# A change to a kernel

A Trainium2 kernel in raw Bass. Each change is traced through the code before it is run; then its result is given, and at the end why.

## The inputs

From the reference program:

~~~python
kernel_name = 'mk_prb_d1_jaxref_r4_59cea6'
~~~

The reference program's inputs, by name, type and shape:

~~~text
L0_attn_x: float32 [2, 2048, 512]
L0_attn_q1_w: float32 [512, 512]
L0_attn_k1_w: float32 [512, 512]
L0_attn_q2_w: float32 [512, 512]
L0_attn_k2_w: float32 [512, 512]
L0_attn_v_w: float32 [512, 512]
L0_attn_o_w: float32 [512, 512]
L0_attn_lambda_param: float32 [16]
L0_ffn_Wr: float32 [512, 32]
L0_ffn_Wg: float32 [32, 512, 352]
L0_ffn_Wu: float32 [32, 512, 352]
L0_ffn_Wd: float32 [32, 352, 512]
L0_ffn_Wsg: float32 [512, 1408]
L0_ffn_Wsu: float32 [512, 1408]
L0_ffn_Wsd: float32 [1408, 512]
L0_ffn_Wse: float32 [512, 1]
~~~

## The kernel

This version passes the check below. Parts that the changes do not touch are left out, as marked.

~~~python
from contextlib import ExitStack
import concourse.bass as bass
from concourse import mybir
ALU = mybir.AluOpType
ACT = mybir.ActivationFunctionType
F32 = mybir.dt.float32
F32R = mybir.dt.float32r
BF16 = mybir.dt.bfloat16
I32 = mybir.dt.int32
U32 = mybir.dt.uint32
AX_X = mybir.AxisListType.X
P = 128
B, S, D = 2, 2048, 512
H, DH = 16, 32
T = B * S
KT = D // P
BLK = 512
NBLK = T // BLK
BPB = S // BLK
TPB = BLK // P
HEADS = B * H
ITERS = HEADS * BPB
E, TOPK, CAP = 32, 4, 64
F, FS = 352, 1408
FN = -(-F // P)
F0 = [min(f * P, F - P) for f in range(FN)]
FPAD = FN * P - F
FSN = FS // P
ROW = D + 16
C_TOK, C_W, C_E = D, D + 1, D + 1 + TOPK
LN_EPS = 1e-5
FAR = 1.0e6
Q_SCALE = float(DH) ** -0.5
NG = 4 * KT
NGV = NG + TPB
def allocators(nc, ctx, stage):
    def sb(name, shape, dt=F32):
        return ctx.enter_context(nc.sbuf_tensor(f"{stage}_{name}", shape, dt))
    def ps(name, shape, dt=F32):
        return ctx.enter_context(nc.psum_tensor(f"{stage}_{name}", shape, dt))
    def sem(name):
        return ctx.enter_context(nc.semaphore(f"{stage}_{name}"))
    return sb, ps, sem
def stand(eng, passed):
    eng.sem_inc(passed, 1)
def linker(eng, order, per_round):
    done = [0]
    def link(ins, i):
        done[0] = done[0] % per_round + 1
        ins.then_inc(order, 1)
        eng.wait_ge(order, i * per_round + done[0])
    return link
def project(nc, x, w_dram, wr_dram, xe, xnt_d, qd, kd, vd, gate_d):
    with ExitStack() as ctx:
        sb, ps, sem = allocators(nc, ctx, "project")
        passed = sem("passed")
        NW = 5
        w = sb("w", [P, NW, KT, D])
        wr = sb("wr", [P, KT, E + 1])
        xin = sb("xin", [P, TPB, D])
        xn = sb("xn", [P, TPB, ROW])
        xnT = sb("xnT", [P, KT, BLK])
        ident = sb("ident", [P, P])
        before = sb("before", [P, P], BF16)
        ones = sb("ones", [P, P], BF16)
        e_iota = sb("e_iota", [P, E])
# ... lines 67 to 85 left out
        gate = sb("gate", [P, NBLK * TPB])
# ... lines 87 to 96 left out
        hi = sb("hi", [P, 2, BLK], F32R)
        lo = sb("lo", [P, 2, BLK], F32R)
        vout = sb("vout", [P, 2, D])
        p_turn = [ps(f"p_turn{j}", [P, KT, P]) for j in range(2)]
        p_proj = [ps(f"p_proj{j}", [P, BLK]) for j in range(4)]
        p_lg = ps("p_lg", [P, TPB, P])
        p_pos = ps("p_pos", [P, TPB, P])
        weights_in, consts, iotas, blank_ready, blank_out = map(sem, ("weights_in", "consts", "iotas", "blank_ready", "blank_out"))
        x_free, x_in, eps_ready, var_ready, std_ready = map(sem, ("x_free", "x_in", "eps_ready", "var_ready", "std_ready"))
        xn_ready, turned, xnT_ready, xnT_out, logits = map(sem, ("xn_ready", "turned", "xnT_ready", "xnT_out", "logits"))
        top_ready, ex_ready, mask_ready, pos_ready, idx_ready = map(sem, ("top_ready", "ex_ready", "mask_ready", "pos_ready", "idx_ready"))
        sent, proj_done, hi_ready, lo_ready, v_ready = map(sem, ("sent", "proj_done", "hi_ready", "lo_ready", "v_ready"))
# ... lines 109 to 112 left out
        @block.sync
        def _(sp):
            for n in range(NW):
                sp.dma_start(w[:, n, :, :], w_dram[n].rearrange("(k p) n -> p k n", p=P)).then_inc(weights_in, 16)
            sp.dma_start(wr[:, :, :], wr_dram.rearrange("(k p) n -> p k n", p=P)).then_inc(weights_in, 16)
            with sp.Fori(0, B) as b:
                with sp.Fori(0, BPB) as c:
                    blk = b * BPB + c
                    for n in range(NG):
                        m, ft = n // KT, n % KT
                        for part, stage, ready in ((0, hi, hi_ready), (1, lo, lo_ready)):
                            sp.wait_ge(ready, blk * NG + n + 1)
                            src = stage[:, n % 2, :].bitcast(F32)
                            if m % 2 == 0:
# ... lines 127 to 143 left out
        def _(pool):
# ... lines 145 to 169 left out
            with pool.Fori(0, NBLK) as i:
                pool.wait_ge(x_free, i + 1)
                pool.dma_start(xin[:, :, :], x[bass.ds(i * BLK, BLK), :].rearrange("(t p) d -> p t d", p=P)).then_inc(x_in, 16)
                pool.wait_ge(idx_ready, i + 1)
                stand(pool, passed)
                for t in range(TPB):
                    for k in range(TOPK):
                        pool.indirect_dma_start(xe, bass.IndirectOffsetOnAxis(idx[:, t, k:k + 1], 0), xn[:, t, :], None,
                                                bounds_check=E * CAP - 1, oob_is_err=False).then_inc(sent, 16)
            pool.wait_ge(sent, NBLK * TPB * TOPK * 16)
        @block.tensor
        def _(pe):
            pe.wait_ge(consts, 5)
            pe.wait_ge(weights_in, (NW + 1) * 16)
            with pe.Fori(0, NBLK) as i:
                pe.wait_ge(xn_ready, i + 1)
                for t in range(TPB):
                    if t >= 2:
                        pe.wait_ge(xnT_ready, i * TPB + t - 1)
                    for k in range(KT):
                        last = pe.transpose(p_turn[t % 2][:, k, :], xn[:, t, k * P:(k + 1) * P], ident[:, :])
                    last.then_inc(turned, 1)
                pe.wait_ge(xnT_ready, i * TPB + TPB)
                for t in range(TPB):
                    for k in range(KT):
                        last = pe.matmul(p_lg[:, t, 0:E + 1], xnT[:, k, t * P:(t + 1) * P], wr[:, k, :],
                                         start=(k == 0), stop=(k == KT - 1))
                last.then_inc(logits, 1)
                for n in range(NGV):
                    if n >= 4:
                        pe.wait_ge(lo_ready, i * NG + n - 3)
                    for k in range(KT):
                        if n < NG:
                            lhs, rhs = w[:, n // KT, k, (n % KT) * P:(n % KT + 1) * P], xnT[:, k, :]
                        else:
                            lhs, rhs = xnT[:, k, (n - NG) * P:(n - NG + 1) * P], w[:, 4, k, :]
                        last = pe.matmul(p_proj[n % 4][:, :], lhs, rhs, start=(k == 0), stop=(k == KT - 1))
                    last.then_inc(proj_done, 1)
                    if n == 5:
                        pe.wait_ge(mask_ready, i + 1)
                        for t in range(TPB):
                            pe.matmul(p_pos[:, t, 0:E], before[:, :], mask[:, t, :], start=True, stop=False)
                            for t2 in range(t):
                                pe.matmul(p_pos[:, t, 0:E], ones[:, :], mask[:, t2, :], start=False, stop=False)
                            last = pe.matmul(p_pos[:, t, 0:E], ones[:, :], carry_b[:, :], start=False, stop=True)
                        last.then_inc(pos_ready, 1)
        @block.scalar
        def _(act):
            act.sem_inc(out_slot[0], 32)
            act.sem_inc(out_slot[1], 32)
            act.sem_inc(v_slot[0], 16)
            act.sem_inc(v_slot[1], 16)
            act.sem_inc(xnT_out, 16)
            def std_of(i):
                act.wait_ge(var_ready, i + 1)
                act.activation(std[:, :], mv[:, :, 1], ACT.Sqrt, bias=eps[:, 0:1]).then_inc(std_ready, 1)
            def a_block(i, more):
                for t in range(TPB):
                    act.wait_ge(turned, i * TPB + t + 1)
                    if t == 0:
                        act.wait_ge(xnT_out, i * 16 + 16)
                    act.activation(xnT[:, :, t * P:(t + 1) * P], p_turn[t % 2][:, :, :], ACT.Copy).then_inc(xnT_ready, 1)
                act.wait_ge(xnT_ready, i * TPB + TPB)
                act.dma_start(xnt_d[bass.ds(i, 1), :, :, :].rearrange("o p k t -> (o p) k t"), xnT[:, :, :]).then_inc(xnT_out, 16)
                act.wait_ge(top_ready, i + 1)
                for t in range(TPB):
                    act.activation(ex[:, t, :], top[:, t, 0:TOPK], ACT.Exp, bias=ntop[:, t:t + 1],
                                   accum_out=exs[:, t:t + 1]).then_inc(ex_ready, 1)
                act.activation(se_e[:, :], lg[:, :, E], ACT.Exp, scale=-1.0).then_inc(ex_ready, 1)
                for n in range(NGV):
                    act.wait_ge(proj_done, i * NGV + n + 1)
                    if n < NG:
                        act.wait_ge(out_slot[n % 2], (i * (NG // 2) + n // 2) * 32 + 32)
                        act.activation(hi[:, n % 2, :], p_proj[n % 4][:, :], ACT.Copy,
                                       scale=Q_SCALE if (n // KT) % 2 == 0 else 1.0).then_inc(hi_ready, 1)
                    else:
                        v = n - NG
                        act.wait_ge(v_slot[v % 2], (i * (TPB // 2) + v // 2) * 16 + 16)
                        act.activation(vout[:, v % 2, :], p_proj[n % 4][:, :], ACT.Copy).then_inc(v_ready, 1)
                    if more and n == 9:
                        std_of(i + 1)
            act.wait_ge(eps_ready, 2)
            std_of(0)
            with act.Fori(0, NBLK - 1) as i:
                a_block(i, True)
            a_block(NBLK - 1, False)
            act.wait_ge(xnT_out, NBLK * 16 + 16)
        @block.vector
        def _(dve):
            dve.memset(eps[:, :], LN_EPS).then_inc(eps_ready, 1)
# ... lines 260 to 265 left out
            def norm(i):
                dve.wait_ge(x_in, i * 16 + 16)
                for t in range(TPB):
                    nlink(dve.bn_stats(stats[:, t, :], xin[:, t, :]), i)
                stand(dve, passed)
                for t in range(TPB):
                    last = dve.bn_aggr(mv[:, t, :], stats[:, t, :])
                last.then_inc(var_ready, 1)
                dve.wait_ge(std_ready, i + 1)
                nlink(dve.reciprocal(rstd[:, :], std[:, :]), i)
                dve.wait_ge(var_ready, i + 1)
                if not isinstance(i, int) or i:
                    dve.wait_ge(sent, i * (TPB * TOPK * 16))
                for t in range(TPB):
                    last = dve.tensor_scalar(xn[:, t, 0:D], xin[:, t, :], mv[:, t, 0:1], rstd[:, t:t + 1], ALU.subtract, ALU.mult)
                last.then_inc(xn_ready, 1)
                dve.tensor_copy(xn[:, :, C_TOK], tok_f[:, :]).then_inc(x_free, 1)
            def route(i):
                dve.wait_ge(logits, i + 1)
                rlink(dve.tensor_copy(lg[:, :, :], p_lg[:, :, 0:E + 1]), i)
                stand(dve, passed)
                for t in range(TPB):
                    last = dve.max(top[:, t, :], lg[:, t, 0:E])
                rlink(last, i)
                stand(dve, passed)
                for t in range(TPB):
                    last = dve.max_index(topi[:, t, :], top[:, t, :], lg[:, t, 0:E])
                rlink(last, i)
                dve.tensor_scalar(ntop[:, :], top[:, :, 0], -1.0, None, ALU.mult).then_inc(top_ready, 1)
                rlink(dve.tensor_copy(xn[:, :, C_E:C_E + TOPK], topi[:, :, 0:TOPK]), i)
                rlink(dve.tensor_tensor(eq[:, :, :, :],
                                        e_iota[:, :].rearrange("p (a b e) -> p a b e", a=1, b=1).broadcast_to([P, TPB, TOPK, E]),
                                        xn[:, :, C_E:C_E + TOPK].rearrange("p t (k a) -> p t k a", a=1).broadcast_to([P, TPB, TOPK, E]),
                                        ALU.is_equal), i)
                with nc.allow_low_precision(reason="0 or 1"):
                    rlink(dve.tensor_reduce(mask[:, :, :], eq[:, :, :, :].rearrange("p t k e -> p t e k"), AX_X, ALU.add), i)
                dve.tensor_reduce(blk_n[:, :], mask[:, :, :].rearrange("p t e -> p e t"), AX_X, ALU.add).then_inc(mask_ready, 1)
                dve.wait_ge(ex_ready, i * (TPB + 1) + TPB + 1)
                rlink(dve.reciprocal(exr[:, :], exs[:, :]), i)
                rlink(dve.tensor_tensor(xn[:, :, C_W:C_W + TOPK], ex[:, :, :],
                                        exr[:, :].rearrange("p (t a) -> p t a", a=1).broadcast_to([P, TPB, TOPK]), ALU.mult), i)
                rlink(dve.tensor_scalar(se_e[:, :], se_e[:, :], 1.0, None, ALU.add), i)
                dve.reciprocal(gate[:, bass.ds(i * TPB, TPB)], se_e[:, :]).then_inc(gate_ready, 1)
# ... lines 309 to 323 left out
            def split(i, ns):
                for n in ns:
                    dve.wait_ge(hi_ready, i * NG + n + 1)
                    dve.scalar_tensor_tensor(lo[:, n % 2, :], p_proj[n % 4][:, :], Q_SCALE if (n // KT) % 2 == 0 else 1.0,
                                             hi[:, n % 2, :].bitcast(F32), ALU.mult, ALU.subtract).then_inc(lo_ready, 1)
            def v_block(i, more):
                route(i)
                split(i, range(0, 6))
                place(i)
                split(i, range(6, 9))
                if more:
                    norm(i + 1)
                split(i, range(9, NG))
            norm(0)
            with dve.Fori(0, NBLK - 1) as i:
                v_block(i, True)
            v_block(NBLK - 1, False)
            dve.wait_ge(idx_ready, NBLK)
HALF = S // 2
TILES = ITERS * TPB
PAIRS = TILES // 2
HUGE = 3.0e38
TURN, MEET, MET, LEAVE = 3, 5, 6, 7
DVE_READS = [(t, 0) for t in range(0, TPB, 2)]
ACT_READS = [(t, n) for t in range(TPB) for n in range(4) if (t, n) not in DVE_READS]
# ... lines 349 to 353 left out
def attend(nc, qd, kd, vd, lam, od):
    with ExitStack() as ctx:
        sb, ps, sem = allocators(nc, ctx, "attend")
        passed = sem("passed")
# ... lines 358 to 519 left out
        def _(act):
            def read(i, t, n):
                act.wait_ge(turned, (i * 4 + t) * 4 + n + 1)
                act.activation(aT[t // 2][:, 4 * n:4 * n + 4, (t % 2) * P:(t % 2 + 1) * P], p_t[n % 2][:, :, :], ACT.Copy)\
                   .then_inc(read_act, 1)
            def exp(i, t, m):
                act.wait_ge(lifted, (i * 4 + t) * 4 + 2 * m + 2)
                act.activation(p[t][m][:, :], p[t][m][:, :], ACT.Exp, bias=nmax[:, t, m:m + 1], scale=-1.0,
                               accum_out=sums[:, t, m:m + 1]).then_inc(expd, 1)
            def step(i, t):
                here, last, old, met = (tile_of(i, t, b) for b in (0, 1, TURN, MET))
                if last:
                    exp(*last, 1)
                if old:
                    if (old[1], 0) in ACT_READS:
                        read(*old, 0)
                    read(*old, 1)
                if here:
                    exp(i, t, 0)
                if old:
                    read(*old, 2)
                    read(*old, 3)
                if t % 2 == 0 and met:
                    act.wait_ge(av_done, met[0] * 2 + met[1] // 2 + 1)
                    act.activation(o_sb[:, :], p_o[:, :], ACT.Copy).then_inc(o_read, 1)
            act.sem_inc(o_read, 1)
            run(act, step)
# ... lines 547 to 599 left out
        def _(pool):
# ... lines 601 to 613 left out
            def scale(i, h, t):
# ... lines 615 to 624 left out
                pool.wait_ge(coefs, 3 * n + 3)
                pool.tensor_tensor(p[t][0][:, g1], p[t][0][:, g1], p[t][1][:, g1], ALU.add).then_inc(scaled, 1)
                pool.tensor_tensor(p[t][1][:, g23], p[t][1][:, g23], coef[:, 0:1].broadcast_to([P, HALF]), ALU.mult).then_inc(scaled, 1)
            with pool.Fori(0, B) as b:
                with pool.Fori(0, H) as h:
# ... lines 630 to 632 left out
def shared(nc, xnt_d, gate_d, wsg, wsu, wsd, acc):
    with ExitStack() as ctx:
        sb, ps, sem = allocators(nc, ctx, "shared")
        wg = sb("wg", [P, KT, FS])
        wu = sb("wu", [P, KT, FS])
        wd = sb("wd", [P, FSN, D])
        gate = sb("gate3", [P, NBLK * TPB])
        gcol = sb("gcol", [P, TPB])
        xT = sb("xT", [P, KT, BLK])
        th = sb("th", [P, 2, BLK])
        gg = sb("gg", [P, 2, BLK])
        hT = sb("hT", [P, FSN, BLK])
        y = sb("y", [P, 2, D])
        zero = sb("zero", [CAP, D])
        p_g = [ps(f"p_g{j}", [P, BLK]) for j in range(2)]
        p_u = [ps(f"p_u{j}", [P, BLK]) for j in range(2)]
        p_y = [ps(f"p_y{j}", [P, D]) for j in range(2)]
        wg_in, wu_in, wd_in, gate_in, x_in, zeroed, zero_out = map(
            sem, ("wg_in", "wu_in", "wd_in", "gate_in", "xT_in", "zeroed", "zero_out"))
        g_done, u_done, th_ready, gg_ready, h_ready, y_done, gcol_ready, y_ready = map(
            sem, ("g_done", "u_done", "th_ready", "gg_ready", "h_ready", "y_done", "gcol_ready", "y_ready"))
        y_slot = [sem(f"y_slot{j}") for j in range(2)]
        block = ctx.enter_context(nc.Block())
        @block.sync
        def _(sp):
            def load(i):
                sp.dma_start(xT[:, :, :], xnt_d[bass.ds(i, 1), :, :, :].rearrange("o p k t -> (o p) k t")).then_inc(x_in, 16)
            def store(i):
                for t in range(TPB):
                    sp.wait_ge(y_ready, i * TPB + t + 3)
                    sp.dma_start(acc[bass.ds(i * BLK + t * P, P), :], y[:, t % 2, :]).then_inc(y_slot[t % 2], 16)
            sp.dma_start(wg[:, :, :], wsg.rearrange("(k p) n -> p k n", p=P)).then_inc(wg_in, 16)
            sp.dma_start(wu[:, :, :], wsu.rearrange("(k p) n -> p k n", p=P)).then_inc(wu_in, 16)
            load(0)
            sp.dma_start(wd[:, :, :], wsd.rearrange("(k p) n -> p k n", p=P)).then_inc(wd_in, 16)
            sp.dma_start(gate[:, :], gate_d).then_inc(gate_in, 16)
            sp.wait_ge(zeroed, 1)
            sp.dma_start(acc[T:T + CAP, :], zero[:, :]).then_inc(zero_out, 16)
            with sp.Fori(1, NBLK) as i:
                sp.wait_ge(u_done, i * FSN)
                load(i)
                store(i - 1)
            store(NBLK - 1)
            sp.wait_ge(zero_out, 16)
            for j in range(2):
                sp.wait_ge(y_slot[j], NBLK * TPB // 2 * 16 + 16)
        @block.gpsimd
        def _(pool):
            pool.memset(zero[:, :], 0.0).then_inc(zeroed, 1)
        @block.tensor
        def _(pe):
            pe.wait_ge(wg_in, 16)
            pe.wait_ge(wu_in, 16)
            pe.wait_ge(wd_in, 16)
            with pe.Fori(0, NBLK) as i:
                pe.wait_ge(x_in, i * 16 + 16)
                for f in range(FSN):
                    if f >= 2:
                        pe.wait_ge(h_ready, i * FSN + f - 1)
                    for w, p, done in ((wg, p_g, g_done), (wu, p_u, u_done)):
                        for k in range(KT):
                            last = pe.matmul(p[f % 2][:, :], w[:, k, f * P:(f + 1) * P], xT[:, k, :], start=(k == 0), stop=(k == KT - 1))
                        last.then_inc(done, 1)
                pe.wait_ge(h_ready, i * FSN + FSN)
                for t in range(TPB):
                    pe.wait_ge(y_ready, i * TPB + t + 1)
                    for f in range(FSN):
                        last = pe.matmul(p_y[t % 2][:, :], hT[:, f, t * P:(t + 1) * P], wd[:, f, :], start=(f == 0), stop=(f == FSN - 1))
                    last.then_inc(y_done, 1)
        @block.scalar
        def _(act):
            act.sem_inc(y_ready, 2)
            act.sem_inc(y_slot[0], 16)
            act.sem_inc(y_slot[1], 16)
            with act.Fori(0, NBLK) as i:
                for f in range(FSN):
                    act.wait_ge(g_done, i * FSN + f + 1)
                    act.activation(th[:, f % 2, :], p_g[f % 2][:, :], ACT.Tanh, scale=0.5).then_inc(th_ready, 1)
                act.wait_ge(gcol_ready, i + 1)
                for t in range(TPB):
                    act.wait_ge(y_done, i * TPB + t + 1)
                    act.wait_ge(y_slot[t % 2], (i * 2 + t // 2) * 16 + 16)
                    act.activation(y[:, t % 2, :], p_y[t % 2][:, :], ACT.Copy, scale=gcol[:, t:t + 1]).then_inc(y_ready, 1)
        @block.vector
        def _(dve):
            dve.wait_ge(gate_in, 16)
            with dve.Fori(0, NBLK) as i:
                for f in range(FSN):
                    dve.wait_ge(th_ready, i * FSN + f + 1)
                    dve.scalar_tensor_tensor(gg[:, f % 2, :], th[:, f % 2, :], 1.0, p_g[f % 2][:, :], ALU.add, ALU.mult)\
                       .then_inc(gg_ready, 1)
                    dve.wait_ge(gg_ready, i * FSN + f + 1)
                    dve.wait_ge(u_done, i * FSN + f + 1)
                    dve.scalar_tensor_tensor(hT[:, f, :], gg[:, f % 2, :], 0.5, p_u[f % 2][:, :], ALU.mult, ALU.mult)\
                       .then_inc(h_ready, 1)
                dve.wait_ge(y_ready, i * TPB + 2)
                dve.tensor_copy(gcol[:, :], gate[:, bass.ds(i * TPB, TPB)]).then_inc(gcol_ready, 1)
def experts(nc, xe, wge, wue, wde, acc):
    with ExitStack() as ctx:
        sb, ps, sem = allocators(nc, ctx, "experts")
        passed = sem("passed")
        wg = [sb(f"ewg{j}", [P, KT, F]) for j in range(2)]
        wu = [sb(f"ewu{j}", [P, KT, F]) for j in range(2)]
        wd = [sb(f"ewd{j}", [P, FN, D]) for j in range(2)]
        rows = [sb(f"rows{j}", [CAP, ROW]) for j in range(2)]
        xT = sb("exT", [P, KT, CAP])
        th = sb("eth", [P, FN, CAP])
        gg = sb("egg", [P, FN, CAP])
        hT = [sb(f"ehT{j}", [P, FN, CAP]) for j in range(2)]
# ... lines 742 to 748 left out
        p_g = ps("ep_g", [P, FN, CAP])
        p_u = ps("ep_u", [P, FN, CAP])
        p_y = [ps(f"ep_y{j}", [CAP, D]) for j in range(2)]
        rows_in = [sem(f"rows_in{j}") for j in range(2)]
        gu_in = [sem(f"gu_in{j}") for j in range(2)]
        wd_in = [sem(f"wd_in{j}") for j in range(2)]
        consts4, iota4, xturned, xT_ready, g_done, u_done, th_ready, gg_ready, h_ready = map(
            sem, ("consts4", "iota4", "xturned", "exT_ready", "eg_done", "eu_done", "eth_ready", "egg_ready", "eh_ready"))
        y_done, ye_ready, w_ready, added, tok_ready = map(sem, ("ey_done", "ye_ready", "w_ready", "added", "tok_ready"))
# ... lines 758 to 760 left out
            def load(e, j, first=True):
                if not first:
                    sp.wait_ge(xturned, e - 1)
                    stand(sp, passed)
                    sp.wait_ge(tok_ready, e)
                    stand(sp, passed)
                sp.dma_start(rows[j][:, :], xe[bass.ds(e * CAP, CAP), :]).then_inc(rows_in[j], 16)
                if not first:
                    sp.wait_ge(u_done, e - 1)
                    stand(sp, passed)
                for w, dram in ((wg, wge), (wu, wue)):
                    sp.dma_start(w[j][:, :, :], dram[bass.ds(e, 1), :, :].rearrange("o (k p) f -> p (o k) f", p=P)).then_inc(gu_in[j], 16)
# ... lines 773 to 792 left out
        def _(pool):
            pool.memset(ident[:, :], 0.0).then_inc(iota4, 1)
            for j in range(2):
                pool.memset(wd[j][0:FPAD, 2, :], 0.0).then_inc(consts4, 1)
            pool.wait_ge(iota4, 1)
            pool.affine_select(out=ident[:, :], in_=ident[:, :], compare_op=ALU.not_equal, fill=1.0, base=0,
                               pattern=[[-1, P]], channel_multiplier=1).then_inc(consts4, 1)
            def add(r):
                for j in range(2):
                    e = r * 2 + j
                    pool.wait_ge(ye_ready, e + 3)
                    if not isinstance(e, int) or e:
                        pool.wait_ge(added, e * 16)
                    stand(pool, passed)
                    pool.indirect_dma_start(acc, bass.IndirectOffsetOnAxis(tok[j][:, :], 0), ye[j][:, :], None,
                                            bounds_check=T + CAP - 1, oob_is_err=True, compute_op=ALU.add).then_inc(added, 16)
            add(0)
            with pool.Fori(1, E // 2) as r:
                add(r)
            pool.wait_ge(added, E * 16)
# ... lines 813 to 858 left out
            def copy_x(e):
                act.wait_ge(xturned, e + 1)
                act.activation(xT[:, :, :], p_x[:, :, 0:CAP], ACT.Copy).then_inc(xT_ready, 1)
# ... lines 862 to 889 left out
        def _(dve):
            dve.memset(now[:, :], 0.0).then_inc(tok_ready, 1)
            def pair(r):
                for j in range(2):
                    e = r * 2 + j
                    dve.wait_ge(th_ready, e + 1)
                    dve.scalar_tensor_tensor(gg[:, :, :], th[:, :, :], 1.0, p_g[:, :, :], ALU.add, ALU.mult).then_inc(gg_ready, 1)
                    dve.wait_ge(gg_ready, e + 1)
                    dve.wait_ge(u_done, e + 1)
                    dve.scalar_tensor_tensor(hT[j][:, :, :], gg[:, :, :], 0.5, p_u[:, :, :], ALU.mult, ALU.mult).then_inc(h_ready, 1)
                    dve.wait_ge(rows_in[j], r * 16 + 16)
                    dve.wait_ge(tok_ready, e + 1)
                    dve.wait_ge(ye_ready, e + 1)
                    if not isinstance(r, int):
                        dve.wait_ge(added, e * 16 - 16)
                    dve.scalar_tensor_tensor(mine[:, :], rows[j][:, C_E:C_E + TOPK], now[:, 0:1], rows[j][:, C_W:C_W + TOPK],
                                             ALU.is_equal, ALU.mult, accum_out=weight[j][:, 0:1]).then_inc(w_ready, 1)
                    dve.wait_ge(w_ready, e * 2 + 1)
                    dve.tensor_copy(tok[j][:, :], rows[j][:, C_TOK:C_TOK + 1]).then_inc(w_ready, 1)
                    dve.wait_ge(w_ready, e * 2 + 2)
                    dve.tensor_scalar(now[:, :], now[:, :], 1.0, None, ALU.add).then_inc(tok_ready, 1)
            pair(0)
            with dve.Fori(1, E // 2) as r:
                pair(r)
def finish(nc, x, od, wo_dram, acc, out):
    with ExitStack() as ctx:
        sb, ps, sem = allocators(nc, ctx, "finish")
# ... lines 917 to 923 left out
        p_y = [ps(f"op_y{j}", [P, D]) for j in range(2)]
        wo_in, consts5, iota5, turned, aT_ready, y_done, xf, done = map(
            sem, ("wo_in", "consts5", "iota5", "oturned", "oaT_ready", "oy_done", "xf", "odone"))
# ... lines 927 to 929 left out
        LOADS = (TPB + 2) * 16
        @block.sync
        def _(sp):
            sp.dma_start(wo[:, :, :], wo_dram.rearrange("(k p) n -> p k n", p=P)).then_inc(wo_in, 16)
            for j in range(2):
                sp.sem_inc(stored[j], 16)
            with sp.Fori(0, B) as b:
                with sp.Fori(0, BPB // 2) as r:
                    for j in range(2):
                        c = r * 2 + j
                        i = b * BPB + c
                        sp.wait_ge(stored[j], (b * (BPB // 2) + r) * 16 + 16)
                        for t in range(TPB):
                            src = od[bass.ds(b, 1), :, bass.ds(c, 1), :, t, :].rearrange("b h c p d -> p (b c h) d")
                            sp.dma_start(a[j][:, t, :].rearrange("p (h d) -> p h d", h=H), src).then_inc(blk_in[j], 16)
                        sp.dma_start(xs[j][:, :, :], x[bass.ds(i * BLK, BLK), :].rearrange("(t p) d -> p t d", p=P)).then_inc(blk_in[j], 16)
                        sp.dma_start(ff[j][:, :, :], acc[bass.ds(i * BLK, BLK), :].rearrange("(t p) d -> p t d", p=P)).then_inc(blk_in[j], 16)
        @block.gpsimd
        def _(pool):
            pool.memset(ident[:, :], 0.0).then_inc(iota5, 1)
            pool.wait_ge(iota5, 1)
            pool.affine_select(out=ident[:, :], in_=ident[:, :], compare_op=ALU.not_equal, fill=1.0, base=0,
                               pattern=[[-1, P]], channel_multiplier=1).then_inc(consts5, 1)
        @block.tensor
        def _(pe):
            def turn(n, j, t):
                for k in range(KT):
                    last = pe.transpose(p_t[t % 2][:, k, :], a[j][:, t, k * P:(k + 1) * P], ident[:, :])
                last.then_inc(turned, 1)
            pe.wait_ge(consts5, 1)
            pe.wait_ge(wo_in, 16)
            with pe.Fori(0, NBLK // 2) as r:
                for j in range(2):
                    pe.wait_ge(blk_in[j], r * LOADS + LOADS)
                    for t in range(TPB):
                        n = (r * 2 + j) * TPB + t
                        turn(n, j, t)
                        pe.wait_ge(aT_ready, n + 1)
                        pe.wait_ge(done, n + 1)
                        for k in range(KT):
                            last = pe.matmul(p_y[t % 2][:, :], aT[t % 2][:, k, :], wo[:, k, :], start=(k == 0), stop=(k == KT - 1))
                        last.then_inc(y_done, 1)
        @block.scalar
        def _(act):
            with act.Fori(0, NBLK // 2) as r:
                for j in range(2):
                    for t in range(TPB):
                        act.wait_ge(turned, (r * 2 + j) * TPB + t + 1)
                        act.activation(aT[t % 2][:, :, :], p_t[t % 2][:, :, :], ACT.Copy).then_inc(aT_ready, 1)
                    act.wait_ge(done, (r * 2 + j) * TPB + TPB + 2)
                    act.dma_start(out[bass.ds((r * 2 + j) * BLK, BLK), :].rearrange("(t p) d -> p t d", p=P), xs[j][:, :, :]).then_inc(stored[j], 16)
            for j in range(2):
                act.wait_ge(stored[j], NBLK // 2 * 16 + 16)
        @block.vector
        def _(dve):
            dve.sem_inc(done, 2)
            with dve.Fori(0, NBLK // 2) as r:
                for j in range(2):
                    dve.wait_ge(blk_in[j], r * LOADS + LOADS)
                    for t in range(TPB):
                        n = (r * 2 + j) * TPB + t
                        dve.tensor_tensor(xs[j][:, t, :], xs[j][:, t, :], ff[j][:, t, :], ALU.add).then_inc(xf, 1)
                        dve.wait_ge(xf, n + 1)
                        dve.wait_ge(y_done, n + 1)
                        dve.tensor_tensor(xs[j][:, t, :], p_y[t % 2][:, :], xs[j][:, t, :], ALU.add).then_inc(done, 1)
def build(nc, x, wq1, wk1, wq2, wk2, wv, wo, lam, wr, wge, wue, wde, wsg, wsu, wsd, out):
    def dram(name, shape):
        return nc.dram_tensor(name, shape, F32, kind="Internal").ap()
    xe = dram("xe", [E * CAP, ROW])
    xnt_d = dram("xnt_d", [NBLK, P, KT, BLK])
    qd = dram("qd", [B, H, BPB, 2 * DH, 2, BLK])
    kd = dram("kd", [B, H, 2 * DH, 2, S])
    vd = dram("vd", [B, H, P, S // P, DH])
    gate_d = dram("gate_d", [P, NBLK * TPB])
    od = dram("od", [B, H, BPB, P, TPB, DH])
    acc = dram("acc", [T + CAP, D])
# ... lines 1006 to 1011 left out
def kernel(**inputs):
# ... lines 1013 to 1026 left out
    args = [nc.dram_tensor(f"in_{n}", v.shape, F32, kind="ExternalInput").ap() for n, v in arrays.items()]
    out = nc.dram_tensor("out", [T, D], F32, kind="ExternalOutput").ap()
# ... lines 1029 to 1032 left out
~~~

## The check

Each version is built for the chip and then run in the instruction-level simulator with its race detector on. The run must end, and the outputs must be finite and agree with the reference within bounds. A version can fail by a data race, a semaphore race, a deadlock, NaN or inf, wrong values, a read of memory that it has not written, or a refusal by the build. The simulator fills memory that was never written with NaN and refuses most reads of bytes that still belong to an earlier tile.

## Change 1, to the kernel above

~~~diff
--- before.py
+++ after.py
@@ -31,6 +31,9 @@
 LN_EPS = 1e-5
 FAR = 1.0e6
 Q_SCALE = float(DH) ** -0.5
+SBLK = 256
+NSB = T // SBLK
+TPS = SBLK // P
 NG = 4 * KT
 NGV = NG + TPB
 def allocators(nc, ctx, stage):
@@ -41,6 +44,10 @@
     def sem(name):
         return ctx.enter_context(nc.semaphore(f"{stage}_{name}"))
     return sb, ps, sem
+def products(pe, out, a, b, first, last):
+    pe.matmul(out, a[0], b[0], start=first, stop=False)
+    pe.matmul(out, a[1], b[0], start=False, stop=False)
+    return pe.matmul(out, a[0], b[1], start=False, stop=last)
 def stand(eng, passed):
     eng.sem_inc(passed, 1)
 def linker(eng, order, per_round):
@@ -55,11 +62,13 @@
         sb, ps, sem = allocators(nc, ctx, "project")
         passed = sem("passed")
         NW = 5
-        w = sb("w", [P, NW, KT, D])
+        w = [sb(f"w_{part}", [P, NW, KT, D], F32R) for part in ("hi", "lo")]
+        w_raw = [sb(f"w_raw{j}", [P, KT, D]) for j in range(2)]
         wr = sb("wr", [P, KT, E + 1])
         xin = sb("xin", [P, TPB, D])
         xn = sb("xn", [P, TPB, ROW])
         xnT = sb("xnT", [P, KT, BLK])
+        xT2 = [sb(f"xT_{part}", [P, KT, BLK], F32R) for part in ("hi", "lo")]
         ident = sb("ident", [P, P])
         before = sb("before", [P, P], BF16)
         ones = sb("ones", [P, P], BF16)
@@ -101,6 +110,8 @@
         p_proj = [ps(f"p_proj{j}", [P, BLK]) for j in range(4)]
         p_lg = ps("p_lg", [P, TPB, P])
         p_pos = ps("p_pos", [P, TPB, P])
+        w_in = [sem(f"w_in{j}") for j in range(2)]
+        w_hi, w_split, x_hi, x_split = map(sem, ("w_hi", "w_split", "x_hi", "x_split"))
         weights_in, consts, iotas, blank_ready, blank_out = map(sem, ("weights_in", "consts", "iotas", "blank_ready", "blank_out"))
         x_free, x_in, eps_ready, var_ready, std_ready = map(sem, ("x_free", "x_in", "eps_ready", "var_ready", "std_ready"))
         xn_ready, turned, xnT_ready, xnT_out, logits = map(sem, ("xn_ready", "turned", "xnT_ready", "xnT_out", "logits"))
@@ -113,7 +124,9 @@
         @block.sync
         def _(sp):
             for n in range(NW):
-                sp.dma_start(w[:, n, :, :], w_dram[n].rearrange("(k p) n -> p k n", p=P)).then_inc(weights_in, 16)
+                if n >= 2:
+                    sp.wait_ge(w_split, (n - 1) * KT)
+                sp.dma_start(w_raw[n % 2][:, :, :], w_dram[n].rearrange("(k p) n -> p k n", p=P)).then_inc(w_in[n % 2], 16)
             sp.dma_start(wr[:, :, :], wr_dram.rearrange("(k p) n -> p k n", p=P)).then_inc(weights_in, 16)
             with sp.Fori(0, B) as b:
                 with sp.Fori(0, BPB) as c:
@@ -180,7 +193,7 @@
         @block.tensor
         def _(pe):
             pe.wait_ge(consts, 5)
-            pe.wait_ge(weights_in, (NW + 1) * 16)
+            pe.wait_ge(weights_in, 16)
             with pe.Fori(0, NBLK) as i:
                 pe.wait_ge(xn_ready, i + 1)
                 for t in range(TPB):
@@ -195,15 +208,20 @@
                         last = pe.matmul(p_lg[:, t, 0:E + 1], xnT[:, k, t * P:(t + 1) * P], wr[:, k, :],
                                          start=(k == 0), stop=(k == KT - 1))
                 last.then_inc(logits, 1)
+                pe.wait_ge(x_split, i * TPB + TPB)
                 for n in range(NGV):
+                    if n % KT == 0:
+                        pe.wait_ge(w_split, min(n // KT + 1, NW) * KT)
                     if n >= 4:
                         pe.wait_ge(lo_ready, i * NG + n - 3)
                     for k in range(KT):
                         if n < NG:
-                            lhs, rhs = w[:, n // KT, k, (n % KT) * P:(n % KT + 1) * P], xnT[:, k, :]
+                            lhs = [part[:, n // KT, k, (n % KT) * P:(n % KT + 1) * P] for part in w]
+                            rhs = [part[:, k, :] for part in xT2]
                         else:
-                            lhs, rhs = xnT[:, k, (n - NG) * P:(n - NG + 1) * P], w[:, 4, k, :]
-                        last = pe.matmul(p_proj[n % 4][:, :], lhs, rhs, start=(k == 0), stop=(k == KT - 1))
+                            lhs = [part[:, k, (n - NG) * P:(n - NG + 1) * P] for part in xT2]
+                            rhs = [part[:, 4, k, :] for part in w]
+                        last = products(pe, p_proj[n % 4][:, :], lhs, rhs, k == 0, k == KT - 1)
                     last.then_inc(proj_done, 1)
                     if n == 5:
                         pe.wait_ge(mask_ready, i + 1)
@@ -219,7 +237,7 @@
             act.sem_inc(out_slot[1], 32)
             act.sem_inc(v_slot[0], 16)
             act.sem_inc(v_slot[1], 16)
-            act.sem_inc(xnT_out, 16)
+            act.sem_inc(xnT_out, 64)
             def std_of(i):
                 act.wait_ge(var_ready, i + 1)
                 act.activation(std[:, :], mv[:, :, 1], ACT.Sqrt, bias=eps[:, 0:1]).then_inc(std_ready, 1)
@@ -227,10 +245,15 @@
                 for t in range(TPB):
                     act.wait_ge(turned, i * TPB + t + 1)
                     if t == 0:
-                        act.wait_ge(xnT_out, i * 16 + 16)
+                        act.wait_ge(xnT_out, i * 64 + 64)
+                    act.activation(xT2[0][:, :, t * P:(t + 1) * P], p_turn[t % 2][:, :, :], ACT.Copy).then_inc(x_hi, 1)
                     act.activation(xnT[:, :, t * P:(t + 1) * P], p_turn[t % 2][:, :, :], ACT.Copy).then_inc(xnT_ready, 1)
-                act.wait_ge(xnT_ready, i * TPB + TPB)
-                act.dma_start(xnt_d[bass.ds(i, 1), :, :, :].rearrange("o p k t -> (o p) k t"), xnT[:, :, :]).then_inc(xnT_out, 16)
+                act.wait_ge(x_split, i * TPB + TPB)
+                stand(act, passed)
+                for part in range(2):
+                    for half in range(BLK // SBLK):
+                        act.dma_start(xnt_d[bass.ds(i * (BLK // SBLK) + half, 1), :, part, :, :].rearrange("o p k t -> (o p) k t"),
+                                      xT2[part][:, :, half * SBLK:(half + 1) * SBLK].bitcast(F32)).then_inc(xnT_out, 16)
                 act.wait_ge(top_ready, i + 1)
                 for t in range(TPB):
                     act.activation(ex[:, t, :], top[:, t, 0:TOPK], ACT.Exp, bias=ntop[:, t:t + 1],
@@ -250,10 +273,14 @@
                         std_of(i + 1)
             act.wait_ge(eps_ready, 2)
             std_of(0)
+            for n in range(NW):
+                act.wait_ge(w_in[n % 2], n // 2 * 16 + 16)
+                for k in range(KT):
+                    act.activation(w[0][:, n, k, :], w_raw[n % 2][:, k, :], ACT.Copy).then_inc(w_hi, 1)
             with act.Fori(0, NBLK - 1) as i:
                 a_block(i, True)
             a_block(NBLK - 1, False)
-            act.wait_ge(xnT_out, NBLK * 16 + 16)
+            act.wait_ge(xnT_out, NBLK * 64 + 64)
         @block.vector
         def _(dve):
             dve.memset(eps[:, :], LN_EPS).then_inc(eps_ready, 1)
@@ -280,6 +307,12 @@
                     last = dve.tensor_scalar(xn[:, t, 0:D], xin[:, t, :], mv[:, t, 0:1], rstd[:, t:t + 1], ALU.subtract, ALU.mult)
                 last.then_inc(xn_ready, 1)
                 dve.tensor_copy(xn[:, :, C_TOK], tok_f[:, :]).then_inc(x_free, 1)
+            def split_x(i):
+                for t in range(TPB):
+                    dve.wait_ge(xnT_ready, i * TPB + t + 1)
+                    dve.wait_ge(x_hi, i * TPB + t + 1)
+                    xt = slice(t * P, (t + 1) * P)
+                    dve.tensor_tensor(xT2[1][:, :, xt], xnT[:, :, xt], xT2[0][:, :, xt].bitcast(F32), ALU.subtract).then_inc(x_split, 1)
             def route(i):
                 dve.wait_ge(logits, i + 1)
                 rlink(dve.tensor_copy(lg[:, :, :], p_lg[:, :, 0:E + 1]), i)
@@ -327,6 +360,7 @@
                     dve.scalar_tensor_tensor(lo[:, n % 2, :], p_proj[n % 4][:, :], Q_SCALE if (n // KT) % 2 == 0 else 1.0,
                                              hi[:, n % 2, :].bitcast(F32), ALU.mult, ALU.subtract).then_inc(lo_ready, 1)
             def v_block(i, more):
+                split_x(i)
                 route(i)
                 split(i, range(0, 6))
                 place(i)
@@ -335,6 +369,11 @@
                     norm(i + 1)
                 split(i, range(9, NG))
             norm(0)
+            for n in range(NW):
+                for k in range(KT):
+                    dve.wait_ge(w_hi, n * KT + k + 1)
+                    dve.tensor_tensor(w[1][:, n, k, :], w_raw[n % 2][:, k, :], w[0][:, n, k, :].bitcast(F32), ALU.subtract)\
+                       .then_inc(w_split, 1)
             with dve.Fori(0, NBLK - 1) as i:
                 v_block(i, True)
             v_block(NBLK - 1, False)
@@ -633,100 +672,167 @@
 def shared(nc, xnt_d, gate_d, wsg, wsu, wsd, acc):
     with ExitStack() as ctx:
         sb, ps, sem = allocators(nc, ctx, "shared")
-        wg = sb("wg", [P, KT, FS])
-        wu = sb("wu", [P, KT, FS])
-        wd = sb("wd", [P, FSN, D])
+        wg, wu = ([sb(f"{name}_{part}", [P, KT, FS], F32R) for part in ("hi", "lo")] for name in ("wg", "wu"))
+        wd = [sb(f"wd_{part}", [P, FSN, D], F32R) for part in ("hi", "lo")]
+        raw = [sb(f"raw{j}", [P, 2, KT, P]) for j in range(2)]
+        raw_d = [sb(f"raw_d{j}", [P, D]) for j in range(2)]
         gate = sb("gate3", [P, NBLK * TPB])
-        gcol = sb("gcol", [P, TPB])
-        xT = sb("xT", [P, KT, BLK])
-        th = sb("th", [P, 2, BLK])
-        gg = sb("gg", [P, 2, BLK])
-        hT = sb("hT", [P, FSN, BLK])
+        gcol = sb("gcol", [P, TPS])
+        xT = sb("sxT", [P, 2, KT, SBLK], F32R)
+        th = sb("th", [P, 2, SBLK])
+        gg = sb("gg", [P, 2, SBLK])
+        h = sb("h", [P, 2, SBLK])
+        hT = [sb(f"hT_{part}", [P, FSN, SBLK], F32R) for part in ("hi", "lo")]
         y = sb("y", [P, 2, D])
         zero = sb("zero", [CAP, D])
         p_g = [ps(f"p_g{j}", [P, BLK]) for j in range(2)]
         p_u = [ps(f"p_u{j}", [P, BLK]) for j in range(2)]
         p_y = [ps(f"p_y{j}", [P, D]) for j in range(2)]
-        wg_in, wu_in, wd_in, gate_in, x_in, zeroed, zero_out = map(
-            sem, ("wg_in", "wu_in", "wd_in", "gate_in", "xT_in", "zeroed", "zero_out"))
-        g_done, u_done, th_ready, gg_ready, h_ready, y_done, gcol_ready, y_ready = map(
-            sem, ("g_done", "u_done", "th_ready", "gg_ready", "h_ready", "y_done", "gcol_ready", "y_ready"))
+        gu_in = [sem(f"sgu_in{j}") for j in range(2)]
+        wd_in = [sem(f"swd_in{j}") for j in range(2)]
+        gate_in, x_in, zeroed, zero_out = map(sem, ("gate_in", "xT_in", "zeroed", "zero_out"))
+        w_hi, w_split, d_hi, d_split, hi_ready = map(sem, ("sw_hi", "sw_split", "sd_hi", "sd_split", "sh_hi"))
+        g_done, u_done, th_ready, gg_ready, f_ready, h_ready, y_done, gcol_ready, y_ready = map(
+            sem, ("g_done", "u_done", "th_ready", "gg_ready", "f_ready", "h_ready", "y_done", "gcol_ready", "y_ready"))
         y_slot = [sem(f"y_slot{j}") for j in range(2)]
         block = ctx.enter_context(nc.Block())
+        def gu_piece(f, n):
+            return [part[:, :, f * P:(f + 1) * P] for part in (wg, wu)[n]]
         @block.sync
         def _(sp):
             def load(i):
-                sp.dma_start(xT[:, :, :], xnt_d[bass.ds(i, 1), :, :, :].rearrange("o p k t -> (o p) k t")).then_inc(x_in, 16)
+                sp.dma_start(xT[:, :, :, :].bitcast(F32).rearrange("p s k t -> p (s k t)"),
+                             xnt_d[bass.ds(i, 1), :, :, :, :].rearrange("o p s k t -> (o p) (s k t)")).then_inc(x_in, 16)
+            def load_d(f):
+                if f >= 2:
+                    sp.wait_ge(d_split, f - 1)
+                sp.dma_start(raw_d[f % 2][:, :], wsd[f * P:(f + 1) * P, :]).then_inc(wd_in[f % 2], 16)
             def store(i):
-                for t in range(TPB):
-                    sp.wait_ge(y_ready, i * TPB + t + 3)
-                    sp.dma_start(acc[bass.ds(i * BLK + t * P, P), :], y[:, t % 2, :]).then_inc(y_slot[t % 2], 16)
-            sp.dma_start(wg[:, :, :], wsg.rearrange("(k p) n -> p k n", p=P)).then_inc(wg_in, 16)
-            sp.dma_start(wu[:, :, :], wsu.rearrange("(k p) n -> p k n", p=P)).then_inc(wu_in, 16)
-            load(0)
-            sp.dma_start(wd[:, :, :], wsd.rearrange("(k p) n -> p k n", p=P)).then_inc(wd_in, 16)
-            sp.dma_start(gate[:, :], gate_d).then_inc(gate_in, 16)
+                for t in range(TPS):
+                    sp.wait_ge(y_ready, i * TPS + t + 3)
+                    sp.dma_start(acc[bass.ds(i * SBLK + t * P, P), :], y[:, t, :]).then_inc(y_slot[t], 16)
+            for f in range(FSN):
+                if f >= 2:
+                    sp.wait_ge(w_split, 2 * f - 2)
+                for n, dram in enumerate((wsg, wsu)):
+                    sp.dma_start(raw[f % 2][:, n, :, :], dram[:, f * P:(f + 1) * P].rearrange("(k p) n -> p k n", p=P)).then_inc(gu_in[f % 2], 16)
+                if f == 0:
+                    load(0)
+                    sp.dma_start(gate[:, :], gate_d).then_inc(gate_in, 16)
+                if f >= 2:
+                    load_d(f - 2)
+            load_d(FSN - 2)
+            load_d(FSN - 1)
             sp.wait_ge(zeroed, 1)
             sp.dma_start(acc[T:T + CAP, :], zero[:, :]).then_inc(zero_out, 16)
-            with sp.Fori(1, NBLK) as i:
+            with sp.Fori(1, NSB) as i:
                 sp.wait_ge(u_done, i * FSN)
                 load(i)
                 store(i - 1)
-            store(NBLK - 1)
+            store(NSB - 1)
             sp.wait_ge(zero_out, 16)
             for j in range(2):
-                sp.wait_ge(y_slot[j], NBLK * TPB // 2 * 16 + 16)
+                sp.wait_ge(y_slot[j], NSB * 16 + 16)
         @block.gpsimd
         def _(pool):
             pool.memset(zero[:, :], 0.0).then_inc(zeroed, 1)
         @block.tensor
         def _(pe):
-            pe.wait_ge(wg_in, 16)
-            pe.wait_ge(wu_in, 16)
-            pe.wait_ge(wd_in, 16)
-            with pe.Fori(0, NBLK) as i:
+            def one(i, first=False):
                 pe.wait_ge(x_in, i * 16 + 16)
                 for f in range(FSN):
                     if f >= 2:
-                        pe.wait_ge(h_ready, i * FSN + f - 1)
-                    for w, p, done in ((wg, p_g, g_done), (wu, p_u, u_done)):
+                        pe.wait_ge(f_ready, i * FSN + f - 1)
+                    for n, (w, p, done) in enumerate(((wg, p_g, g_done), (wu, p_u, u_done))):
+                        if first:
+                            pe.wait_ge(w_split, 2 * f + n + 1)
                         for k in range(KT):
-                            last = pe.matmul(p[f % 2][:, :], w[:, k, f * P:(f + 1) * P], xT[:, k, :], start=(k == 0), stop=(k == KT - 1))
+                            last = products(pe, p[f % 2][:, 0:SBLK], [part[:, k, f * P:(f + 1) * P] for part in w],
+                                            [xT[:, part, k, :] for part in range(2)], k == 0, k == KT - 1)
                         last.then_inc(done, 1)
-                pe.wait_ge(h_ready, i * FSN + FSN)
-                for t in range(TPB):
-                    pe.wait_ge(y_ready, i * TPB + t + 1)
+                for t in range(TPS):
+                    pe.wait_ge(y_ready, i * TPS + t + 1)
                     for f in range(FSN):
-                        last = pe.matmul(p_y[t % 2][:, :], hT[:, f, t * P:(t + 1) * P], wd[:, f, :], start=(f == 0), stop=(f == FSN - 1))
+                        if t == 0:
+                            pe.wait_ge(h_ready, i * FSN + f + 1)
+                            if first:
+                                pe.wait_ge(d_split, f + 1)
+                        last = products(pe, p_y[t][:, :], [part[:, f, t * P:(t + 1) * P] for part in hT],
+                                        [part[:, f, :] for part in wd], f == 0, f == FSN - 1)
                     last.then_inc(y_done, 1)
+            one(0, first=True)
+            with pe.Fori(1, NSB) as i:
+                one(i)
         @block.scalar
         def _(act):
             act.sem_inc(y_ready, 2)
             act.sem_inc(y_slot[0], 16)
             act.sem_inc(y_slot[1], 16)
-            with act.Fori(0, NBLK) as i:
-                for f in range(FSN):
-                    act.wait_ge(g_done, i * FSN + f + 1)
-                    act.activation(th[:, f % 2, :], p_g[f % 2][:, :], ACT.Tanh, scale=0.5).then_inc(th_ready, 1)
+            def halve_gu(f):
+                act.wait_ge(gu_in[f % 2], f // 2 * 32 + 32)
+                for n in range(2):
+                    act.activation(gu_piece(f, n)[0], raw[f % 2][:, n, :, :], ACT.Copy).then_inc(w_hi, 1)
+            def halve_d(f):
+                act.wait_ge(wd_in[f % 2], f // 2 * 16 + 16)
+                act.activation(wd[0][:, f, :], raw_d[f % 2][:, :], ACT.Copy).then_inc(d_hi, 1)
+            def one(i, first=False):
+                for f in range(FSN + 1):
+                    if f < FSN:
+                        if first and f < FSN - 2:
+                            halve_gu(f + 2)
+                        act.wait_ge(g_done, i * FSN + f + 1)
+                        act.activation(th[:, f % 2, :], p_g[f % 2][:, 0:SBLK], ACT.Tanh, scale=0.5).then_inc(th_ready, 1)
+                    if first and f:
+                        halve_d(f - 1)
+                    if f:
+                        act.wait_ge(f_ready, i * FSN + f)
+                        act.activation(hT[0][:, f - 1, :], h[:, (f - 1) % 2, :], ACT.Copy).then_inc(hi_ready, 1)
                 act.wait_ge(gcol_ready, i + 1)
-                for t in range(TPB):
-                    act.wait_ge(y_done, i * TPB + t + 1)
-                    act.wait_ge(y_slot[t % 2], (i * 2 + t // 2) * 16 + 16)
-                    act.activation(y[:, t % 2, :], p_y[t % 2][:, :], ACT.Copy, scale=gcol[:, t:t + 1]).then_inc(y_ready, 1)
+                for t in range(TPS):
+                    act.wait_ge(y_done, i * TPS + t + 1)
+                    act.wait_ge(y_slot[t], i * 16 + 16)
+                    act.activation(y[:, t, :], p_y[t][:, :], ACT.Copy, scale=gcol[:, t:t + 1]).then_inc(y_ready, 1)
+            for f in range(2):
+                halve_gu(f)
+            one(0, first=True)
+            with act.Fori(1, NSB) as i:
+                one(i)
         @block.vector
         def _(dve):
+            def rest_gu(f):
+                for n in range(2):
+                    w_h, w_l = gu_piece(f, n)
+                    dve.wait_ge(w_hi, 2 * f + n + 1)
+                    dve.tensor_tensor(w_l, raw[f % 2][:, n, :, :], w_h.bitcast(F32), ALU.subtract).then_inc(w_split, 1)
+            def rest_d(f):
+                dve.wait_ge(d_hi, f + 1)
+                dve.tensor_tensor(wd[1][:, f, :], raw_d[f % 2][:, :], wd[0][:, f, :].bitcast(F32), ALU.subtract).then_inc(d_split, 1)
+            def one(i, first=False):
+                for f in range(FSN + 1):
+                    if f < FSN:
+                        if first and f < FSN - 2:
+                            rest_gu(f + 2)
+                        dve.wait_ge(th_ready, i * FSN + f + 1)
+                        dve.scalar_tensor_tensor(gg[:, f % 2, :], th[:, f % 2, :], 1.0, p_g[f % 2][:, 0:SBLK], ALU.add, ALU.mult)\
+                           .then_inc(gg_ready, 1)
+                        dve.wait_ge(gg_ready, i * FSN + f + 1)
+                        dve.wait_ge(u_done, i * FSN + f + 1)
+                        dve.scalar_tensor_tensor(h[:, f % 2, :], gg[:, f % 2, :], 0.5, p_u[f % 2][:, 0:SBLK], ALU.mult, ALU.mult)\
+                           .then_inc(f_ready, 1)
+                    if first and f:
+                        rest_d(f - 1)
+                    if f:
+                        dve.wait_ge(hi_ready, i * FSN + f)
+                        dve.tensor_tensor(hT[1][:, f - 1, :], h[:, (f - 1) % 2, :], hT[0][:, f - 1, :].bitcast(F32), ALU.subtract)\
+                           .then_inc(h_ready, 1)
+                dve.wait_ge(y_ready, i * TPS + 2)
+                dve.tensor_copy(gcol[:, :], gate[:, bass.ds(i * TPS, TPS)]).then_inc(gcol_ready, 1)
+            for f in range(2):
+                rest_gu(f)
             dve.wait_ge(gate_in, 16)
-            with dve.Fori(0, NBLK) as i:
-                for f in range(FSN):
-                    dve.wait_ge(th_ready, i * FSN + f + 1)
-                    dve.scalar_tensor_tensor(gg[:, f % 2, :], th[:, f % 2, :], 1.0, p_g[f % 2][:, :], ALU.add, ALU.mult)\
-                       .then_inc(gg_ready, 1)
-                    dve.wait_ge(gg_ready, i * FSN + f + 1)
-                    dve.wait_ge(u_done, i * FSN + f + 1)
-                    dve.scalar_tensor_tensor(hT[:, f, :], gg[:, f % 2, :], 0.5, p_u[f % 2][:, :], ALU.mult, ALU.mult)\
-                       .then_inc(h_ready, 1)
-                dve.wait_ge(y_ready, i * TPB + 2)
-                dve.tensor_copy(gcol[:, :], gate[:, bass.ds(i * TPB, TPB)]).then_inc(gcol_ready, 1)
+            one(0, first=True)
+            with dve.Fori(1, NSB) as i:
+                one(i)
 def experts(nc, xe, wge, wue, wde, acc):
     with ExitStack() as ctx:
         sb, ps, sem = allocators(nc, ctx, "experts")
@@ -996,7 +1102,7 @@
     def dram(name, shape):
         return nc.dram_tensor(name, shape, F32, kind="Internal").ap()
     xe = dram("xe", [E * CAP, ROW])
-    xnt_d = dram("xnt_d", [NBLK, P, KT, BLK])
+    xnt_d = dram("xnt_d", [NSB, P, 2, KT, SBLK])
     qd = dram("qd", [B, H, BPB, 2 * DH, 2, BLK])
     kd = dram("kd", [B, H, 2 * DH, 2, S])
     vd = dram("vd", [B, H, P, S // P, DH])
~~~

### Trace

1. The diff, in order.
 - Constants: SBLK=256, NSB=16, TPS=2. `products` issues three matmuls.
 - Project buffers: `w` becomes F32R hi and lo; `w_raw` x2 and `xT2` hi/lo are new. New semaphores: `w_in[2]`, `w_hi`, `w_split`, `x_hi`, `x_split`.
 - Project SP: weights go through `w_raw`; `weights_in` now carries `wr` only.
 - Project PE: waits 16 on `weights_in`, then on `x_split` and `w_split`; projections use `products`.
 - Project ACT: second copy out of `p_turn`, four DMAs to `xnt_d`, `xnT_out` in steps of 64, weight hi copies.
 - Project DVE: `split_x` and the weight residual loop.
 - Shared: rewritten with 256-token blocks, hi/lo operands, staged `raw` and `raw_d`, `h`, and a peeled first block.
 - `xnt_d` becomes [16, P, 2, KT, 256].

2. Space. Shared per partition: wg and wu 4 x 22528 = 90112; wd 45056; raw 8192; raw_d 4096; gate and gcol 136; xT 8192; th, gg, h 6144; hT 22528; y 4096; zero 2048. Project: w 81920, w_raw 16384, xT2 16384, xnT 8192, xin 8192, xn 8448, hi/lo/vout 12288, wr 528, ident 512: 153848 at most, with some small tensors in left-out lines. About 59000 bytes remain for those. PSUM in shared is six banks.

3. Weight staging in project. Can SP overwrite `w_raw` too early? n=2 waits `w_split` >= 4, which is all four k of n=0; n=3 waits 8; n=4 waits 12. Each `w_split` follows DVE's `wait_ge(w_hi, n * KT + k + 1)`, so ACT's read has ended too. ACT waits `w_in[0]` at 16, 32, 48 and `w_in[1]` at 16, 32. The next DMA on one semaphore is issued only after the prior count was waited for, so fills cannot mix.

4. Start order. DVE runs `norm(0)`, then the weight loop; ACT runs `std_of(0)`, then its weight loop. `norm(0)` needs `std_ready` 1, which ACT gives before touching weights. SP reaches `wr` after `w_split` 12, then `weights_in` reaches 16. Nothing in either weight loop needs PE. Some consts and Pool setup is in left-out lines and is not judged.

5. PE weight waits: n=0 gives 4, n=4 gives 8, n=8 gives 12, n=12 gives 16, n=16 gives min(5,5)*4=20. The projection index n//KT matches each, and V reads `part[:, 4, k, :]`. In later blocks these are already met.

6. `xT2` and `xnT` reuse. ACT in block 1 overwrites `xT2[0]`. Is PE still reading it? ACT finished block 0 with `proj_done` >= 20, the last V group. The four DMAs of block 0 are covered by `xnT_out` >= 128 = initial 64 + 4*16. DVE's reads are covered because ACT waited `x_split` >= 4. At the last block i=7 the wait is 512 and the final one is 576 = 8*64+64; both counts match. `xT2[1]` is written by DVE after `xnT_ready` 5 in block 1, itself after those ACT waits, so the same chain protects it.

7. `p_turn` is now read twice by ACT. The `xnT_ready` increment sits on the second copy. PE's wait `i * TPB + t - 1` before t=2 gives 1, the second read of t=0. ScalarE is strict FIFO by the Trainium skill's PSUM page, and the first copy also precedes it in the engine's stream. DVE reads `xnT`, not that bank, so no ACT/DVE bank clash is added.

8. Does `x_split` make a cycle? PE issues the logits before waiting for it; DVE's `split_x(i)` needs only `xnT_ready` and `x_hi`; ACT waits for it before `top_ready`. DVE reaches `split_x(i+1)` after `split(i, range(9, NG))`, whose `hi_ready` values ACT emits before leaving block i. The order is acyclic.

9. Numbers. `products` sums hi*hi, lo*hi, hi*lo, with start only on the first product of k=0. Only lo*lo is dropped. One group per `p_proj` bank is open, so the first-matmul flag clears nothing else. Routing keeps fp32 `xnT` and `wr`. Q scaling remains in the ACT copy and the DVE split.

10. `xnt_d` layout. Project writes slot i*2+half, part, [P, KT, 256]; shared loads slot i as "(o p) (s k t)" into `xT` [P,2,KT,256]. Orders agree. Bitcasts make both sides F32, so no cast is asked of an HWDGE DMA. Stored bits were already produced by F32R writes.

11. Shared SP staging. f=2 waits `w_split` 2, f=3 waits 4, f=10 waits 18. `load_d(2)` waits `d_split` 1, `load_d(10)` waits 9. Each names both consumers of the slot through `w_hi` or `d_hi`. `gu_in[0]` gets 32 per f, and ACT waits 32, 64, ..., 192 for both DMAs together.

12. Could staging deadlock? SP f=4 needs `rest_gu(2)`, done in DVE trip 0; its `load_d(2)` needs `rest_d(0)`, DVE trip 1. That trip needs ACT trip 1: `halve_gu(3)` (SP f=3) and `halve_d(0)` (SP f=2). In general SP f needs DVE trip f-3, which needs SP at most f-1. At the tail, `load_d(9)` needs `rest_d(7)` in trip 8 and `load_d(10)` needs `rest_d(8)` in trip 9; both are reached.

13. Gate/up banks. PE at f=2 waits `f_ready` 1, after DVE's `h` write read `p_u[0]`, which followed the `p_g[0]` reads. `w_split` targets are 1, 2, ..., 22, and DVE emits 22. ACT at trip f waits `g_done` f+1, which depends on `f_ready` f-1, earlier than what that trip must still supply.

14. `h` slots. DVE trip 2 overwrites h[0]. ACT's copy of h[0] was in ACT trip 1, and DVE trip 1 waited `hi_ready` 1 before its own subtract. DVE's `gg_ready` wait in trip 2 sits after that subtract and before the overwrite. th[0] at ACT trip 2 follows `g_done` 3, hence `f_ready` 1. Across blocks, trip 11 drains f=10.

15. Down projection. PE at t=0 waits `h_ready` f+1 and, when first, `d_split` f+1; t=1 reuses data already waited for. hT of block i is rewritten only after ACT waited `y_done` 2i+2, and DVE's lo write follows `hi_ready`. `y_ready` starts at 2: i=1, t=0 waits 3, the read of p_y[0]. gcol at i=1 waits 4, both scale reads. SP's first store waits 3; `y_slot` ends at 16*16+16=272. The gate slice i*2..i*2+1 is the right token-tile pair.

16. Operand legality: new DVE subtractions have SBUF inputs starting at partition 0, ACT copies write SBUF, matmul operands are both F32R, and outputs of 256 or 512 fp32 stay in one bank.

17. Weighing. No fault is found. The riskiest new access is reuse of `h` across ACT and DVE, closed by `dve.wait_ge(hi_ready, i * FSN + f)`; next is `xT2` overwritten under its DMAs, closed by `act.wait_ge(xnT_out, i * 64 + 64)`. The left-out allocations in project leave slight doubt. The forecast is a pass.

Verdict before the run: it passes the check (chance of passing: 88 in 100).

### Result

The version passed the check.

## Why change 1 passed

A near version deadlocked:

~~~text
DeadlockException: Deadlock detected!
simulate(): machine quiescent with 18 timeline(s) still parked — deadlock:
  core 0 I-1218: parked on SemWait { wait: SyncWait { sync_type: semaphore, id: 119, ant_name: Some("project_std_ready"), wait_mode: sem_ge_imm, wait_value: Some(1), wait_reg: None }, receive_overhead_ns: 7 }
  core 0 I-429: parked on SemWait { wait: SyncWait { sync_type: semaphore, id: 129, ant_name: Some("project_idx_ready"), wait_mode: sem_ge_reg, wait_value: None, wait_reg: Some("Pool_tmp_418") }, receive_overhead_ns: 8 }
[cut]
~~~

From that version to this one:

~~~diff
--- before.py
+++ after.py
@@ -111,5 +111,5 @@
         p_lg = ps("p_lg", [P, TPB, P])
         p_pos = ps("p_pos", [P, TPB, P])
-        w_in = [sem(f"w_in{n}") for n in range(NW)]
+        w_in = [sem(f"w_in{j}") for j in range(2)]
         w_hi, w_split, x_hi, x_split = map(sem, ("w_hi", "w_split", "x_hi", "x_split"))
         weights_in, consts, iotas, blank_ready, blank_out = map(sem, ("weights_in", "consts", "iotas", "blank_ready", "blank_out"))
@@ -127,5 +127,5 @@
                 if n >= 2:
                     sp.wait_ge(w_split, (n - 1) * KT)
-                sp.dma_start(w_raw[n % 2][:, :, :], w_dram[n].rearrange("(k p) n -> p k n", p=P)).then_inc(w_in[n], 16)
+                sp.dma_start(w_raw[n % 2][:, :, :], w_dram[n].rearrange("(k p) n -> p k n", p=P)).then_inc(w_in[n % 2], 16)
             sp.dma_start(wr[:, :, :], wr_dram.rearrange("(k p) n -> p k n", p=P)).then_inc(weights_in, 16)
             with sp.Fori(0, B) as b:
@@ -195,5 +195,4 @@
             pe.wait_ge(consts, 5)
             pe.wait_ge(weights_in, 16)
-            pe.wait_ge(w_split, NW * KT)
             with pe.Fori(0, NBLK) as i:
                 pe.wait_ge(xn_ready, i + 1)
@@ -212,4 +211,6 @@
                 pe.wait_ge(x_split, i * TPB + TPB)
                 for n in range(NGV):
+                    if n % KT == 0:
+                        pe.wait_ge(w_split, min(n // KT + 1, NW) * KT)
                     if n >= 4:
                         pe.wait_ge(lo_ready, i * NG + n - 3)
@@ -238,8 +239,4 @@
             act.sem_inc(v_slot[1], 16)
             act.sem_inc(xnT_out, 64)
-            for n in range(NW):
-                act.wait_ge(w_in[n], 16)
-                for k in range(KT):
-                    act.activation(w[0][:, n, k, :], w_raw[n % 2][:, k, :], ACT.Copy).then_inc(w_hi, 1)
             def std_of(i):
                 act.wait_ge(var_ready, i + 1)
@@ -277,4 +274,8 @@
             act.wait_ge(eps_ready, 2)
             std_of(0)
+            for n in range(NW):
+                act.wait_ge(w_in[n % 2], n // 2 * 16 + 16)
+                for k in range(KT):
+                    act.activation(w[0][:, n, k, :], w_raw[n % 2][:, k, :], ACT.Copy).then_inc(w_hi, 1)
             with act.Fori(0, NBLK - 1) as i:
                 a_block(i, True)
~~~

The easiest place to break is the start of the project stage, where the new weight staging meets the first normalisation. DVE runs `norm(0)` first and parks on `dve.wait_ge(std_ready, i + 1)`; only afterwards does it issue the residuals that increment `w_split`. SP may refill `w_raw[0]` for n=2 only after `sp.wait_ge(w_split, (n - 1) * KT)`, that is 4.

In this version ACT calls `std_of(0)` before its weight loop. `std_ready` therefore reaches 1, `norm(0)` ends, DVE supplies `w_split`, and SP and ACT proceed.

The near version had ACT's weight loop ahead of `std_of(0)`. ACT could copy n=0 and n=1, then waited on `w_in[2]`. That DMA needed `w_split` 4 from DVE, which needed `std_ready` 1 from ACT: a cycle. The message names the DVE end, `project_std_ready` with wait value 1. Pool's park on `project_idx_ready` follows from it. The ACT and SP waits are not in the printed part of the message and are read from the code.

The deciding rule comes from the code: each engine's stream meets its waits in program order. The `w_in` regrouping is not part of the cycle. PE's early `w_split` wait was not part of it either, since neither weight loop needs PE.

On a chip. No chip run of this version is shown, and a pass in the simulator leaves that open.

The trace in hindsight. The forecast was right. Step 4 decided it: "`norm(0)` needs `std_ready` 1, which ACT gives before touching weights" is the order that the near version lacked. Step 2 has one false sum: "153848 at most". The listed project tensors come to 152848 bytes, which leaves about 60000 of about 212800, not about 59000. The pass settles its doubt about the left-out project allocations. The shared sum of 190600 recounts correctly. Step 4 left the consts and Pool setup unjudged because those lines are not printed; the pass settles that for the simulator. Step 17 ranked the `h` and `xT2` reuse as riskiest and did not name the start order, though step 4 had closed it.

To carry over. When a staged preload with a bounded number of raw slots is added before a pipelined loop, follow each engine's prologue in program order and check that no engine enters the preload before giving a signal that the slot-freeing engine waits for first.
